# Two-layer transformer: differential attention, ramp-biased attention, feed-forward and routed experts

A Trainium2 kernel in raw Bass, and a series of changes to it. Each change is traced through the code, then its result is given.

For each of two batches the kernel runs a differential attention layer and a second attention layer of 16 heads taken in eight pairs, with feed-forward chunks and routed experts, all in one block of per-engine programs ordered by semaphores. Many float32 products are formed in three passes over high and low parts: usually ACT writes the high part, and DVE or Pool subtracts to get the low part. In the second attention, PE walks the tokens of `FIRST1`: `U` units project queries and keys, `V` units project values, and `a` pieces are scores for the row maxima of the first pair. SP copies the projected rows into the stacked buffers `KS` and `QS`, counted on `k_first`, `q_first`, `ks_in` and `qs_in`. The eight PSUM banks are shared by all these units, so each reuse rests on a count such as `u_lo`, `v1_done` or `a_used`.

## The inputs

The reference program's inputs, by name, type and shape:

~~~text
L0_attn_hidden_states: float32 [2, 1024, 256]
L0_attn_Wqkv_w: float32 [4096, 256]
L0_attn_Wqkv_b: float32 [4096]
L0_attn_lambda_q1: float32 [128]
L0_attn_lambda_k1: float32 [128]
L0_attn_lambda_q2: float32 [128]
L0_attn_lambda_k2: float32 [128]
L0_attn_subln_w: float32 [256]
L0_attn_out_w: float32 [256, 2048]
L0_attn_out_b: float32 [256]
L0_ffn_W1: float32 [1024, 256]
L0_ffn_W2: float32 [256, 1024]
L0_ffn_W3: float32 [1024, 256]
L1_attn_Wq: float32 [256, 256]
L1_attn_bq: float32 [256]
L1_attn_Wk: float32 [256, 256]
L1_attn_bk: float32 [256]
L1_attn_Wv: float32 [256, 256]
L1_attn_bv: float32 [256]
L1_attn_Wo: float32 [256, 256]
L1_attn_bo: float32 [256]
L1_ffn_w12: float32 [8, 256, 256]
L1_ffn_w3: float32 [8, 256, 128]
L1_ffn_router_w: float32 [8, 256]
L1_ffn_expert_bias: float32 [8]
L1_ffn_sw1: float32 [1024, 256]
L1_ffn_sw2: float32 [1024, 256]
L1_ffn_sw3: float32 [256, 1024]
~~~

## The kernel

This version passes the check below. Parts that the changes do not touch are left out, as marked.

~~~python
from contextlib import ExitStack
import numpy as np
import concourse.bass as bass
from concourse import mybir
F32 = mybir.dt.float32
F32R = mybir.dt.float32r
BF16 = mybir.dt.bfloat16
ACT = mybir.ActivationFunctionType
ALU = mybir.AluOpType
AX = mybir.AxisListType
P = 128
B, T, HID = 2, 1024, 256
NT = T // P
KC = HID // P
HALF = 512
EPS = 1e-5
D0 = 128
GROUPS0 = 4
HEADS0 = 8
E0 = 2 * D0
LAMBDA_INIT = float(0.8 - 0.6 * np.exp(-0.3 * 1))
SCALE0 = float(D0 ** -0.5)
PROJ0 = 2 * D0 + 2 * 2 * D0 + E0
UNITS0 = 12
SPLIT_STEPS = (8, 9, 10, 11)
STEPS0 = 2 * NT
HEADS1, D1 = 16, 16
SLOT1 = 64
LOW_K1 = 48
PAIRS1 = HEADS1 // 2
K_PAIRS, Q_PAIRS = 4, 3
STACK_LOADS = 8
FIRST_LOADS = 6
PIECES1 = 24
RING1 = 3
PT_COLS = 12 * 512
A_FREE = 1024
GROUPS_V, ROUNDS_V = 5, 2
MAX_ROW = 32
SCALE1 = float(D1 ** -0.5)
CH_F0, CH_SHARED, CH_ROUTED = 8, 8, 8
EXPERTS = 8
CHUNKS = CH_F0 + CH_SHARED + CH_ROUTED
QUAD = 4
FFN_COLS = 2 * KC * P + HID
def build(nc, d):
    with ExitStack() as ctx:
        program(nc, d, ctx)
def program(nc, d, ctx):
    def sem(name):
        return ctx.enter_context(nc.semaphore(name))
    def sb(name, shape, dt=F32, scope=ctx):
        return scope.enter_context(nc.sbuf_tensor(name, shape, dt))
    ps = [ctx.enter_context(nc.psum_tensor(f"ps{i}", [P, 2 * HALF], F32)) for i in range(4)]
    ring = [ps[0][:, 0:HALF], ps[0][:, HALF:], ps[1][:, 0:HALF], ps[1][:, HALF:]]
    xt_bank = [ps[2][:, 0:HALF], ps[2][:, HALF:], ps[3][:, 0:HALF], ps[3][:, HALF:]]
    X = sb("X", [P, NT, HID])
# ... lines 58 to 66 left out
    rbias = sb("rbias", [P, EXPERTS])
    first = sb("first", [P, EXPERTS])
    neglam = sb("neglam", [P, 1])
    Wa_raw = sb("Wa_raw", [P, KC, PROJ0])
# ... lines 71 to 90 left out
    with ExitStack() as s:
        O = sb("O", [P, NT, 4, E0], F32, s)
# ... lines 93 to 135 left out
    with ExitStack() as s:
# ... lines 137 to 142 left out
        LG = Hf[0]
        sc = sb("sc", [P, NT, EXPERTS], F32, s)
        sel = sb("sel", [P, NT, EXPERTS], F32, s)
        ta = sb("ta", [P, NT, EXPERTS], F32, s)
        tb = sb("tb", [P, NT, EXPERTS], F32, s)
        comb = sb("comb", [P, NT, EXPERTS], F32, s)[:]
        oh = sb("oh", [P, NT, EXPERTS], F32, s)[:]
        tm = sb("tm", [P, NT], F32, s)
    with ExitStack() as s:
        QK_h = sb("QK_h", [P, 4, T], F32R, s)
        QK_l = sb("QK_l", [P, 4, T], F32R, s)
        PT = sb("PT", [P, PT_COLS], F32, s)
        QS = sb("QS", [P, 2 * Q_PAIRS, T], F32R, s)
        KS = sb("KS", [P, K_PAIRS, T], F32R, s)
        nmax1 = sb("nmax1", [P, NT, 2], F32, s)
        nmax1_part = sb("nmax1_part", [P, 2, NT // 2, 2], F32, s)
        rsum1 = sb("rsum1", [P, 4, 4], F32, s)
        with ExitStack() as r:
            Wb_raw = sb("Wb_raw", [P, KC, 4 * P], F32, r)
            Wb_h = sb("Wb_h", [P, KC, 4 * P], F32R, r)
            Wb_l = sb("Wb_l", [P, KC, 4 * P], F32R, r)
            masked = sb("masked", [P, RING1, HALF], BF16, r)
        O1 = sb("O1", [P, NT, HID], F32, s)
        OTs = Wv_raw[:].rearrange("p a c n -> p (a c n)")[:, 0:HALF]
        O1T_h, O1T_l = QS[:, 0:KC], QS[:, KC:2 * KC]
    const_in = sem("const_in")
    w2_in = sem("w2_in")
    x_in = sem("x_in")
    out_done = sem("out_done")
    wa_in = sem("wa_in")
    ba_in = sem("ba_in")
    wo_in = sem("wo_in")
    w2_out = sem("w2_out")
    fw_in = [sem("fw_in0"), sem("fw_in1")]
    wb_in = sem("wb_in")
    wv_in = sem("wv_in")
    rw_in = sem("rw_in")
    pre_dve = sem("pre_dve")
    pre_act = sem("pre_act")
    pre_pe = sem("pre_pe")
    pre_hi = sem("pre_hi")
    w2_ready = sem("w2_ready")
    z_done = sem("z_done")
    ln_st = sem("ln_st")
    ln_ag = sem("ln_ag")
# ... lines 188 to 250 left out
    v1_mm = sem("v1_mm")
    v1_done = sem("v1_done")
    vb_done = sem("vb_done")
    wb_hi = sem("wb_hi")
    wb_lo = sem("wb_lo")
    ramp_in = sem("ramp_in")
    rows_ready = sem("rows_ready")
    rows_out = sem("rows_out")
    u_mm = sem("u_mm")
    u_hi = sem("u_hi")
    u_lo = sem("u_lo")
    ks_in = [sem(f"ks_in{i}") for i in range(K_PAIRS)]
    qs_in = [sem(f"qs_in{i}") for i in range(Q_PAIRS)]
    a_ready = sem("a_ready")
    a_used = sem("a_used")
    nm_both = sem("nm_both")
    nm_hi = sem("nm_hi")
    nm_lo = sem("nm_lo")
    nt_ps = sem("nt_ps")
    n_done = sem("n_done")
    t_ready = sem("t_ready")
    t_used = sem("t_used")
    pv1_done = sem("pv1_done")
    ots_done = sem("ots_done")
    o_ps = sem("o_ps")
    rs1_done = sem("rs1_done")
    k_first = sem("k_first")
    q_first = sem("q_first")
    o1_done = sem("o1_done")
    o1t_ps = sem("o1t_ps")
    o1t_hi = sem("o1t_hi")
    o1t_lo = sem("o1t_lo")
    y1_mm = sem("y1_mm")
    def pass3(pe, out, a_h, a_l, b_h, b_l, start, stop, **kw):
        nc.tensor.matmul(out, a_h, b_h, start=start, stop=False, **kw)
        nc.tensor.matmul(out, a_h, b_l, start=False, stop=False, **kw)
        return nc.tensor.matmul(out, a_l, b_h, start=False, stop=stop, **kw)
    def tile(i, n=P):
        return slice(i * n, (i + 1) * n)
    def key_span(i):
        w = (i + 1) * P
        return [(a, min(w, a + HALF)) for a in range(0, w, HALF)]
    def v_tiles(s):
        return (2 * s, 2 * s + 1) if s < 2 else (s + 2,) if s + 2 < NT else ()
    def out_bank(t, alone):
        return ps[2 if alone and t % 2 else 3][:, HALF:]
    def root_cols(a, half):
        return a.rearrange("p (h t) -> p h t", h=2)[:, :, tile(half, NT // 2)]
    def v_bank(t):
        return ps[3 - t % 2][:, HALF:HALF + E0]
    def tail0(last):
        u = [("u", i) for i in range(UNITS0)]
        if last:
            return [("t", STEPS0 - 2), ("v", STEPS0 - 3), ("t", STEPS0 - 1), ("v", STEPS0 - 2), ("r", 0), ("o", 0),
                    ("v", STEPS0 - 1)]
        return [("t", STEPS0 - 2), *u[0:2], ("v", STEPS0 - 3), *u[2:4], ("t", STEPS0 - 1), ("v", STEPS0 - 2), ("r", 0),
                *u[4:9], ("v", STEPS0 - 1), *u[9:10], ("r", 1), *u[10:]]
    def out0(s, late):
        t = 2 * (s - NT) + 1
        if s == NT - 1:
            return [] if late else [("t", 0)]
        if not NT <= s < NT + NT // 2:
            return []
        return [("t", i) for i in (t + late,) if i < NT] + [("y", t - 1 + late)]
    def bank1(i):
        return ps[i // 2][:, tile(i % 2, HALF)]
    def slot1(p):
        order = """a0 a1 t0 a2 a3 w4 a4 c0 a5 t1 a6 t2 a7 t3 a8 t4 a9 o0 t5 a10 v0 t6 m0 t7 a11 t8 a12
                   t9 a13 t10 a14 n0 a15 t11 t12 t13 a16 a17 v1 a18 t14 a19 t15 a20 t16 a21 t17 t18 a22
                   a23 t19 v2 t20 v3 t21 m1 t22 t23 n1""".split()
        tokens = [(x.rstrip("0123456789"), int(x.lstrip("abcdefghijklmnopqrstuvwxyz"))) for x in order]
        late = (("w", GROUPS_V - 1), ("c", 0), ("o", 0))
        if p == 0:
            return [t for t in tokens if t not in late]
        if p == PAIRS1 - 1:
            return [t for t in tokens if t[0] not in ("a", "m", "n")]
        return list(late) if p == PAIRS1 else tokens
    FIRST1 = [(x.rstrip("0123456789"), int(x.lstrip("abcdefghijklmnopqrstuvwxyzVU"))) for x in
              """U0 U1 V0 V1 V2 V3 U2 U3 U4 U5 a0 a1 a2 a3 U6 a4 a5 U7 a6 a7 m0 V4 V5 a8 a9 V6 V7 a10 a11 n0
                 a12 a13 a14 a15 a16 a17 a18 a19 a20 a21 a22 a23 m1 n1""".split()]
    def unit1_bank(n):
        return bank1(n // 4 * 4 + n % 2)
    def value1_bank(t):
        return bank1(2 + t // 4 * 4 + t % 2)[:, 0:HID]
    def unit1(n):
        return 2 * (n // 4) + n % 2, n // 2 % 2
    def quads(eng, n, body):
        if n > 2:
            with eng.Fori(0, n - 1) as q:
                body(q, False)
        else:
            body(0, False)
        body(n - 1, True)
    def a_piece(j):
        n, k = (j // 4, j % 4) if j < 8 else (j % 2, 4 + (j - 8) // 2)
        i, a = (k, 0) if k < 4 else (4 + (k - 4) // 2, (k - 4) % 2 * HALF)
        return n, i, a, min((i + 1) * P, a + HALF)
    def t_piece(j):
        kb, n, half = (j // 4, j // 2 % 2, j % 2) if j < 16 else (4 + (j - 16) // 2, j % 2, 1)
        return n, kb, half, max(half * HALF, kb * P), (half + 1) * HALF
    T_INDEX = {t_piece(j)[:3]: j for j in range(PIECES1)}
    def v_round(r):
        found = []
        for c in range(4):
            todo = [(kb, n, q) for kb in range(NT) for n, q in ((0, c), (1, 3 - c)) if kb <= 2 * q + 1]
            found.append((c, *todo[r]))
        return found
    def v_group(k):
        return [m for r in range(k * ROUNDS_V, (k + 1) * ROUNDS_V) for m in v_round(r)]
    def v_last(p, j):
        n, kb, half = t_piece(j)[:3]
        return GROUPS_V * p + max(k for k in range(GROUPS_V) for c, b_, n_, q in v_group(k) if (b_, n_, q // 2) == (kb, n, half))
    PT_AT, PT_FREE = {}, {}
    owner, at = {}, 0
    for p in range(PAIRS1):
        for j in range(PIECES1):
            a, z = t_piece(j)[3:]
            at = at if at + z - a <= PT_COLS else 0
            blocks = range(at // P, (at + z - a) // P)
            PT_AT[p, j] = at
            PT_FREE[p, j] = max((v_last(*owner[i]) for i in blocks if i in owner), default=None)
            owner.update((i, (p, j)) for i in blocks)
            at += z - a
    LN_B = 4 * NT
    UNITS_IT = UNITS0 + NT
    R_B = 20
    STORES = 4
    TAKES = NT // 2 * (EXPERTS + 1)
    CONSTS = 8
    FILLS = 9
    block = ctx.enter_context(nc.Block())
    @block.sync
    def _(sp):
        def load_wa(g):
            sp.dma_start(Wa_raw[:], d["wa"][g]).then_inc(wa_in, 16)
        def load_ba(g):
            sp.dma_start(ba[:], d["ba"][g]).then_inc(ba_in, 16)
            sp.dma_start(bva[:], d["bva"][g].partition_broadcast(P)).then_inc(ba_in, 16)
        def load_key_rows(b, p, cols, done):
            half, slot = p // 4, p % K_PAIRS
            for h in (2 * p, 2 * p + 1):
                at, heads = h % 2 * SLOT1, slice(h % 8 * D1, h % 8 * D1 + D1)
                for row, src in ((at, QK_h), (at + D1, QK_h), (at + LOW_K1, QK_l)):
                    sp.dma_start(KS[row:row + D1, slot, cols].bitcast(F32),
                                 src[heads, 2 * half + 1, cols].bitcast(F32)).then_inc(done, 16)
        def load_key_ramps(p, done):
            for h in (2 * p, 2 * p + 1):
                at = h % 2 * SLOT1 + MAX_ROW
                sp.dma_start(KS[at:at + 4, p % K_PAIRS].bitcast(F32), d["krows"][h]).then_inc(done, 16)
        def load_keys(b, p):
            if p == 0:
                sp.wait_ge(filled, FILLS * b + FILLS)
                sp.nop(nofuse=True)
            if p >= K_PAIRS:
                sp.wait_ge(t_ready, PIECES1 * (PAIRS1 * b + p - K_PAIRS + 1))
            load_key_ramps(p, ks_in[p % K_PAIRS] if p else k_first)
            if p == 0:
                load_query_ones(0, q_first)
                for h in range(2):
                    sp.wait_ge(u_lo, 8 * b + 2 * h + 2)
                    load_key_rows(b, p, tile(h, HALF), ks_in[0] if h else k_first)
                    load_query_rows(b, p, tile(h, HALF), qs_in[0] if h else q_first)
                return
            if p == 4:
                sp.wait_ge(u_lo, 8 * b + 8)
            load_key_rows(b, p, slice(0, T), ks_in[p % K_PAIRS])
            load_queries(b, p)
        def load_query_rows(b, p, cols, done):
            half, slot = p // 4, p % Q_PAIRS
            for h in (2 * p, 2 * p + 1):
                at, heads = h % 2 * SLOT1, slice(h % 8 * D1, h % 8 * D1 + D1)
                for row, src in ((at, QK_h), (at + D1, QK_l), (at + LOW_K1, QK_h)):
                    sp.dma_start(QS[row:row + D1, 2 * slot + h % 2, cols].bitcast(F32),
                                   src[heads, 2 * half, cols].bitcast(F32)).then_inc(done, 16)
        def load_query_ones(p, done):
            for h in range(2):
                at = h * SLOT1 + MAX_ROW
                sp.dma_start(QS[at:at + 4, 2 * (p % Q_PAIRS) + h].bitcast(F32), d["qrows"]).then_inc(done, 16)
        def load_first_queries(b, h):
            if h == 0:
                load_query_ones(0, q_first)
            sp.wait_ge(u_lo, 8 * b + 2 * h + 2)
            sp.nop(nofuse=True)
            load_query_rows(b, 0, tile(h, HALF), qs_in[0] if h else q_first)
        def load_queries(b, p):
            if p >= Q_PAIRS:
                sp.wait_ge(t_ready, PIECES1 * (PAIRS1 * b + p - Q_PAIRS + 1))
                sp.nop(nofuse=True)
            load_query_ones(p, qs_in[p % Q_PAIRS])
            if p == 4:
                sp.wait_ge(u_lo, 8 * b + 8)
                sp.nop(nofuse=True)
            load_query_rows(b, p, slice(0, T), qs_in[p % Q_PAIRS])
        def load_chunk(b, c, j, down):
            cc = b * CHUNKS + c
            sp.wait_ge(fw_lo, cc + 1)
            sp.dma_start(Fw_raw[j % 2][:, 0:2 * KC * P], d["fa"][c]).then_inc(fw_in[j % 2], 16)
            sp.dma_start(Fw_raw[j % 2][:, 2 * KC * P:], down).then_inc(fw_in[j % 2], 16)
        def load_x(b):
            sp.dma_start(Xn[:], d["x"][b].rearrange("(t p) n -> p t n", p=P)).then_inc(x_in, 16)
        sp.dma_start(w2a[:], d["w2"]).then_inc(w2_in, 16)
        sp.dma_start(hada_raw[:], d["hada"]).then_inc(w2_in, 16)
        sp.dma_start(ramp[:], d["ramp"]).then_inc(ramp_in, 16)
        load_x(0)
        for t, src in ((ident, "ident"), (mask_raw, "mask"), (bb, "bb"), (subln, "subln")):
            sp.dma_start(t[:], d[src]).then_inc(const_in, 16)
        for t, src in ((rows_bc, "rows"), (lam_in, "lam"), (rbias, "rbias"), (first, "first")):
            sp.dma_start(t[:], d[src].partition_broadcast(P)).then_inc(const_in, 16)
        load_wa(0)
        load_ba(0)
        sp.wait_ge(w2_ready, 4)
        sp.dma_start(d["w2s"].rearrange("c p n -> p c n"), w2b[:]).then_inc(w2_out, 16)
        sp.wait_ge(rows_ready, 3)
        for r in range(2):
            sp.dma_start(d["krows"][:, r], ones[:]).then_inc(rows_out, 16)
        sp.dma_start(d["krows"][:, 2:4], ramp_hl[:].bitcast(F32)).then_inc(rows_out, 16)
        sp.dma_start(d["qrows"][0:2], zeros[:]).then_inc(rows_out, 16)
        sp.dma_start(d["qrows"][2:4], ones[0:2]).then_inc(rows_out, 16)
        sp.wait_ge(w2_out, 16)
        sp.wait_ge(rows_out, 80)
        with sp.Fori(0, B) as b:
# ... lines 472 to 499 left out
            for q in range(STORES):
                sp.wait_ge(ln_done, LN_B * b + LN_B - NT + (q + 1) * (NT // STORES))
                t = slice(q * (NT // STORES), (q + 1) * (NT // STORES))
                sp.dma_start(d["out"][b].rearrange("(t p) n -> p t n", p=P)[:, t], X[:, t]).then_inc(out_done, 16)
        sp.wait_ge(out_done, 16 * STORES * B + 1)
    @block.tensor
    def _(pe):
# ... lines 507 to 519 left out
        def wait_xt(b, k, h=1):
            pe.wait_ge(xt_lo, LN_B // 2 * b + 4 * k + 2 * h + 2)
        def project0(it, u):
            if u == 0:
                pe.wait_ge(wa_lo, 4 * it + 4)
            if u < UNITS0:
# ... lines 526 to 528 left out
                for c in range(KC):
                    mm = pass3(pe, ring[u % 4], Wa_h[:, c, w], Wa_l[:, c, w], XT_h[:, c, n], XT_l[:, c, n],
                               c == 0, c == KC - 1)
            else:
                t, w = u - UNITS0, slice(UNITS0 // 2 * P, PROJ0)
                if t >= 2:
                    pe.wait_ge(pj_dve, UNITS_IT * it + u - 1)
# ... lines 536 to 547 left out
        def out_product(it, t):
# ... lines 549 to 551 left out
            for c in range(4):
                mm = pass3(pe, ring[t % 2 * 2 + 1][:, 0:HID], OT_h[t % 2][:, c, :], OT_l[t % 2][:, c, :], Wo_h[:, c, :],
                           Wo_l[:, c, :], c == 0, c == 3)
            mm.then_inc(y_mm, 1)
        def attn0_group(b, g, out, last):
# ... lines 557 to 565 left out
            def scores(n):
                h, i = n // NT, n % NT
                if out and n == NT + NT // 2:
                    pe.wait_ge(y_added, 3 * NT * b + NT * g)
                if n == 0:
# ... lines 571 to 616 left out
            for kind, n in tail0(last):
                if kind == "u":
                    if n % 2 == 0 and n < 4:
                        pe.wait_ge(exp_done[n // 2], STEPS0 * it + STEPS0)
                    project0(it + 1, n)
# ... lines 622 to 649 left out
        def down(b, c, j, expert=None):
            cc = b * CHUNKS + c
            w = slice(2 * KC * P, FFN_COLS)
            for t in range(NT):
                if t % 4 == 0:
                    pe.wait_ge(h_lo, 2 * cc + t // 4 + 5)
                if expert is not None and t % 2 == 0:
                    pe.wait_ge(y_taken, TAKES * b + NT // 2 * (expert + 1) + t // 2 + 1)
                mm = pass3(pe, ring[t // 2][:, tile(t % 2, HID)], H_h[j % 2][:, tile(t)], H_l[j % 2][:, tile(t)],
                           Fw_h[j][:, w], Fw_l[j][:, w], expert is not None, True, skip_group_check=True)
                if t in (1, 3, 5):
                    mm.then_inc(y_bank, 1)
            mm.then_inc(down_mm, 1)
        def ffn(b, layer, c0, shared, routed):
            def body(q, last, expert=None):
                for j in range(QUAD):
                    c = q * QUAD + (c0 + j)
                    if not (last and j == QUAD - 1):
                        gate_up(b, c + 1, (j + 1) % QUAD)
                    if j == 0 and expert is None:
                        pe.wait_ge(y_zero, 3 * b + 2 * layer + 1)
                    down(b, c, j, None if expert is None else expert + j)
# ... lines 672 to 680 left out
        def values1(b, t):
            if t == 0:
                pe.wait_ge(wv_lo, b + 1)
            if t % 4 >= 2:
                pe.wait_ge(v1_done, NT * b + t - 1)
            for c in range(KC):
                mm = pass3(pe, value1_bank(t), XT_h[:, c, tile(t)], XT_l[:, c, tile(t)], Wv_h[:, 0, c, :],
                           Wv_l[:, 0, c, :], c == 0, c == KC - 1)
            mm.then_inc(v1_mm, 1)
        def project1(b, n):
            if n == 0:
                pe.wait_ge(wb_lo, b + 1)
            if n % 4 >= 2:
                pe.wait_ge(u_lo, 8 * b + n - 1)
            r, h = unit1(n)
            w, x = tile(r // 2 + r % 2 * 2), tile(h, HALF)
            for c in range(KC):
                mm = pass3(pe, unit1_bank(n), Wb_h[:, c, w], Wb_l[:, c, w], XT_h[:, c, x], XT_l[:, c, x], c == 0, c == KC - 1)
            mm.then_inc(u_mm, 1)
        def score_piece(b, p, j):
            n, i, a, z = a_piece(j)
            if p == j == 0:
                for done in (k_first, q_first):
                    pe.wait_ge(done, 16 * STACK_LOADS * (b + 1))
            if j == (0 if p else 8):
                for ring, done in ((K_PAIRS, ks_in), (Q_PAIRS, qs_in)):
                    first = FIRST_LOADS if p % ring == 0 else STACK_LOADS
                    batch = first + STACK_LOADS * (len(range(p % ring, PAIRS1, ring)) - 1)
                    pe.wait_ge(done[p % ring], 16 * (batch * b + first + STACK_LOADS * (p // ring)))
            if p == 0 and j < RING1:
                pe.wait_ge(*((u_lo, 8 * b + 3), (u_lo, 8 * b + 4), (v1_done, NT * b + 3))[j])
            pe.wait_ge(a_used, PIECES1 * (PAIRS1 * b + p) + j + 1 - RING1 + A_FREE)
            mm = nc.tensor.matmul(bank1(j % RING1)[:, 0:z - a], QS[:, 2 * (p % Q_PAIRS) + n, tile(i)],
                                  KS[:, p % K_PAIRS, a:z], start=True, stop=True)
            mm.then_inc(a_ready, 1)
        def max_rows(b, p, half):
            G = PAIRS1 * b + p
            pe.wait_ge(nm_lo, 2 * G + half + 1)
            if half == 0 and p == 0:
                pe.wait_ge(v1_done, NT * b + NT)
            if half == 1:
                pe.wait_ge(n_done, 4 * G + 2)
            elif p >= 2:
                pe.wait_ge(o1_done, G - 1)
            for i in range(4):
                mm = nc.tensor.transpose(bank1(7)[:, tile(i)], nmax1_cols[:, 4 * half + i, :].bitcast(F32), ident[:])
            mm.then_inc(nt_ps, 1)
        def attn1_pair(b, p):
            G = PAIRS1 * b + p
            def score_piece_t(j):
                n, kb, half, a, z = t_piece(j)
                if j in (0, 1, 3):
                    pe.wait_ge(n_done, 4 * G + (1, 3, 3, 4)[j])
                if p == 0 and j < RING1:
                    pe.wait_ge(*((v1_done, NT * b + 4), (u_lo, 8 * b + 7), (u_lo, 8 * b + 8))[j])
                pe.wait_ge(t_used, PIECES1 * G + j + 1)
                bank, base = bank1(RING1 + j % RING1), z - HALF
                mm = nc.tensor.matmul(bank[:, a - base:], KS[:, p % K_PAIRS, tile(kb)], QS[:, 2 * (p % Q_PAIRS) + n, a:z],
                                      start=True, stop=True)
                if a == kb * P:
# ... lines 741 to 743 left out
            def weigh_values(p, k):
                G = PAIRS1 * b + p
                last = max(T_INDEX[n, kb, q // 2] for c, kb, n, q in v_group(k))
                pe.wait_ge(t_used, PIECES1 * G + last + 1 + RING1)
                if k == 0:
                    pe.wait_ge(ots_done, G + 1)
                if k == 0 and p == 0:
                    pe.wait_ge(vb_done, NT * b + NT)
                for c, kb, n, q in v_group(k):
                    cut = P if kb == 2 * q + 1 else 0
                    j = T_INDEX[n, kb, q // 2]
                    at = PT_AT[p, j] + q * 2 * P - t_piece(j)[3]
                    mm = nc.tensor.matmul(bank1(6)[32 * c:32 * c + 32, n * 2 * P + cut:(n + 1) * 2 * P],
                                          Vs[:, kb, 2 * p + n, :], PT[:, at + cut:at + 2 * P], start=kb == 0 and n == 0, stop=True,
                                          skip_group_check=True, tile_position=(0, 32 * c))
                mm.then_inc(pv1_done, 1)
# ... lines 760 to 781 left out
        def attn1_out(b):
# ... lines 783 to 789 left out
            for t in range(NT):
                pe.wait_ge(o1t_lo, 4 * b + t // 2 + 1)
                for c in range(KC):
                    mm = pass3(pe, ring[t // 2][:, tile(t % 2, HID)], O1T_h[:, c, tile(t)], O1T_l[:, c, tile(t)],
                               Wv_h[:, 1, c, :], Wv_l[:, 1, c, :], c == 0, c == KC - 1)
                mm.then_inc(y1_mm, 1)
# ... lines 796 to 852 left out
    def _(act):
        def x_parts(b, k, h):
            for j in (2 * h, 2 * h + 1):
                act.wait_ge(xt_ps, LN_B // 2 * b + 4 * k + j + 1)
                nc.scalar.copy(XT_h[:, :, tile(j, 2 * P)], xt_bank[j].rearrange("p (c n) -> p c n", c=KC)).then_inc(xt_hi, 1)
        def ln_sqrt(b, k, h):
            act.wait_ge(ln_ag, LN_B * b + NT * k + 4 * h + 4)
            nc.scalar.activation(sd[:, tile(h, 4)], mv[:, tile(h, 4), 1], ACT.Sqrt, bias=eps_col[:]).then_inc(ln_sd, 1)
        def split_wa(it, i):
            if i == 0:
                act.wait_ge(wa_in, 16 * it + 16)
                q = slice(2 * D0, UNITS0 // 2 * D0)
                nc.scalar.mul(Wa_raw[:, :, q], Wa_raw[:, :, q], SCALE0).then_inc(wa_scaled, 1)
                act.wait_ge(wa_scaled, it + 1)
            part = (slice(None), i // 2, tile(i % 2, PROJ0 // 2))
            nc.scalar.copy(Wa_h[part], Wa_raw[part]).then_inc(wa_hi, 1)
        def scale_ba(it):
            act.wait_ge(ba_in, 32 * it + 32)
            nc.scalar.mul(ba[:, 2:6], ba[:, 2:6], SCALE0).then_inc(ba_scaled, 1)
            act.wait_ge(ba_scaled, it + 1)
        def take0(it, u):
            if u < UNITS0:
                act.wait_ge(pj_mm, UNITS_IT * it + u + 1)
                dst = K_h[:, u // 2, tile(u % 2, HALF)] if u < 4 else \
                    Q_h[:, (u - 4) // 4, (u - 4) // 2 % 2, tile(u % 2, HALF)]
                nc.scalar.activation(dst, ring[u % 4], ACT.Identity, bias=ba[:, u // 2:u // 2 + 1]).then_inc(pj_hi, 1)
        def out_root(it, half):
            act.wait_ge(or_var, 2 * it + half + 1)
            nc.scalar.activation(root_cols(orms[:, 1], half), root_cols(orms[:, 0], half), ACT.Sqrt).then_inc(or_act, 1)
        def out_high(it, t, alone=False):
            if t >= 2:
                act.wait_ge(y_mm, NT * it + t - 1)
            act.wait_ge(ot_ps, NT * it + t + 1)
            nc.scalar.copy(OT_h[t % 2][:], out_bank(t, alone).rearrange("p (c n) -> p c n", c=4)).then_inc(ot_hi, 1)
        def attn0_group(b, g, out, last):
            it = b * GROUPS0 + g
            def project_out(s, late):
                for kind, t in out0(s, late) if out else ():
                    if kind == "t":
                        out_high(it - 1, t)
            def high(n):
                w = (n % NT + 1) * P
                act.wait_ge(pt_ps, STEPS0 * it + n + 1)
                if n >= 2:
                    act.wait_ge(pv_done, STEPS0 * it + n - 1)
                nc.scalar.copy(PT_h[n % 2][:, 0:w], ps[2][:, 0:w]).then_inc(pt_hi, 1)
            def squares(n):
                act.wait_ge(o_done, STEPS0 * it + n + 1)
                act.wait_ge(sq_done, STEPS0 * it + n + 1)
                nc.scalar.activation(sq_junk[:].unsqueeze(1), O[:, n % NT, bass.ds(g % 2 * 2 + n // NT, 1), :], ACT.Square,
                                     accum_out=ssq[:, bass.ds(g % 2 * STEPS0 + n, 1)]).then_inc(sq_done, 1)
            for s in range(STEPS0):
# ... lines 905 to 909 left out
                for m, e in ((0, E1[s % 2]), (1, E2[s % 2])):
                    if m == 1 and s != NT:
                        project_out(s, 0)
                    act.wait_ge(nmax_ready[m], STEPS0 * it + s + 1)
# ... lines 914 to 953 left out
        def ffn_split(b, c, j):
            cc = b * CHUNKS + c
            act.wait_ge(fw_in[j % 2], b * (CHUNKS * 16) + (c + (2 - j % 2)) * 16)
            nc.scalar.copy(Fw_h[j][:], Fw_raw[j % 2][:]).then_inc(fw_hi, 1)
        def ffn(b, c0, chunks):
            def body(q, last):
                for j in range(QUAD):
                    c = q * QUAD + (c0 + j)
                    cc = b * CHUNKS + c
                    if not (last and j == QUAD - 1):
                        ffn_split(b, c + 1, (j + 1) % QUAD)
                    act.wait_ge(down_mm, cc + 1)
# ... lines 966 to 972 left out
        def split_wb(it):
            act.wait_ge(wb_in, 16 * it + 16)
            nc.scalar.copy(Wb_h[:], Wb_raw[:]).then_inc(wb_hi, 1)
        def project1(b, n):
            r, h = unit1(n)
            act.wait_ge(u_mm, 8 * b + n + 1)
            nc.scalar.activation(QK_h[:, r, tile(h, HALF)], unit1_bank(n), ACT.Identity, bias=bb[:, r:r + 1]).then_inc(u_hi, 1)
        def max_rows(b, p, half):
            act.wait_ge(nt_ps, 2 * (PAIRS1 * b + p) + half + 1)
            for n in range(2):
                rows = slice(n * SLOT1 + MAX_ROW, n * SLOT1 + MAX_ROW + 2)
                nc.scalar.copy(QS[rows, 2 * (p % Q_PAIRS) + n, tile(half, HALF)], bank1(7)[rows]).then_inc(n_done, 1)
        def attn1_pair(b, p):
            G = PAIRS1 * b + p
            for kind, n in slot1(p):
                if kind == "t":
                    _, kb, half, a, z = t_piece(n)
                    at = a - (z - HALF)
                    if PT_FREE[p, n] is not None:
                        act.wait_ge(pv1_done, GROUPS_V * PAIRS1 * b + PT_FREE[p, n] + 1)
                    act.wait_ge(t_ready, PIECES1 * G + n + 1)
                    nc.scalar.activation(PT[:, PT_AT[p, n]:PT_AT[p, n] + z - a], bank1(RING1 + n % RING1)[:, at:], ACT.Exp,
                                         scale=SCALE1).then_inc(t_used, 1)
                elif kind == "n":
# ... lines 997 to 1000 left out
        def attn1_out(b):
            for j in range(NT // 2):
                act.wait_ge(o1t_ps, 4 * b + j + 1)
                nc.scalar.copy(O1T_h[:, :, tile(j, 2 * P)],
                               xt_bank[j].rearrange("p (c n) -> p c n", c=KC)).then_inc(o1t_hi, 1)
        def router(b):
            act.wait_ge(lg_t, b + 1)
            nc.scalar.activation(ta[:], ps[1][:].rearrange("p (t n) -> p t n", t=NT)[:, :, 0:EXPERTS], ACT.Exp,
                                 scale=-1.0).then_inc(sig_exp, 1)
# ... lines 1010 to 1020 left out
        with act.Fori(0, B) as b:
# ... lines 1022 to 1038 left out
            for kind, n in FIRST1:
# ... lines 1040 to 1043 left out
                elif kind == "V":
                    act.wait_ge(v1_mm, NT * b + n + 1)
                    nc.scalar.copy(Vs[:, n, :, 0:D1], value1_bank(n).rearrange("p (h e) -> p h e", h=HEADS1)).then_inc(v1_done, 1)
                elif kind == "n":
                    max_rows(b, 0, n)
# ... lines 1049 to 1064 left out
    def _(dve):
        def x_parts(b, k, h):
            for j in (2 * h, 2 * h + 1):
                dve.wait_ge(xt_hi, LN_B // 2 * b + 4 * k + j + 1)
                n = tile(j, 2 * P)
                nc.vector.tensor_tensor(XT_l[:, :, n], xt_bank[j].rearrange("p (c n) -> p c n", c=KC),
                                        XT_h[:, :, n].bitcast(F32), ALU.subtract).then_inc(xt_lo, 1)
        def residual(b, k, t, y):
            return nc.vector.tensor_tensor(X[:, t, :], y, X[:, t, :], ALU.add)
        def stats(b, k, t):
            dve.wait_ge(z_done, LN_B * b + NT * k + t + 1)
            nc.vector.bn_stats(st[:, t, :], X[:, t, :]).then_inc(ln_st, 1)
        def moments(b, k, h):
            dve.wait_ge(ln_st, LN_B * b + NT * k + 4 * h + 4)
            dve.nop(nofuse=True)
            for t in range(4 * h, 4 * h + 4):
                nc.vector.bn_aggr(mv[:, t, :], st[:, t, :]).then_inc(ln_ag, 1)
# ... lines 1082 to 1104 left out
        def take0(it, u):
            h, l = (K_h, K_l) if u < 4 else (Q_h, Q_l)
            at = (slice(None), u // 2) if u < 4 else (slice(None), (u - 4) // 4, (u - 4) // 2 % 2)
            at += (tile(u % 2, HALF),)
            dve.wait_ge(pj_hi, UNITS0 * it + u + 1)
            nc.vector.scalar_tensor_tensor(out=l[at], in0=ring[u % 4], scalar=ba[:, u // 2:u // 2 + 1],
                                           in1=h[at].bitcast(F32), op0=ALU.add,
                                           op1=ALU.subtract).then_inc(pj_dve, 1)
        def out_mean(it, g, half):
            dve.wait_ge(sq_done, STEPS0 * it + (STEPS0 if half else STEPS0 - NT // 2) + 1)
            nc.vector.tensor_scalar(root_cols(orms[:, 0], half), root_cols(ssq[:, bass.ds(g % 2 * STEPS0, STEPS0)], half),
                                    1.0 / E0, EPS, ALU.mult, ALU.add).then_inc(or_var, 1)
        def out_rstd(it, half):
            dve.wait_ge(or_act, 2 * it + half + 1)
            nc.vector.reciprocal(root_cols(orstd[:], half), root_cols(orms[:, 1], half)).then_inc(or_done, 1)
            dve.wait_ge(or_done, 2 * it + half + 1)
        def out_normalise(it, g, t):
            if t >= 2:
                dve.wait_ge(ot_ps, NT * it + t - 1)
            for h in range(2):
                ins = nc.vector.tensor_scalar(On[t % 2][:, h:h + 1, :], O[:, t, bass.ds(g % 2 * 2 + h, 1), :],
                                              orstd[:, h * NT + t:h * NT + t + 1], None, ALU.mult)
            ins.then_inc(on_done, 1)
        def out_low(it, t, alone=False):
            dve.wait_ge(ot_hi, NT * it + t + 1)
            nc.vector.tensor_tensor(OT_l[t % 2][:], out_bank(t, alone).rearrange("p (c n) -> p c n", c=4),
                                    OT_h[t % 2][:].bitcast(F32), ALU.subtract).then_inc(ot_lo, 1)
        def attn0_group(b, g, out, last):
            it = b * GROUPS0 + g
            def project_out(s, late):
                for kind, t in out0(s, late) if out else ():
# ... lines 1136 to 1139 left out
                    else:
                        dve.wait_ge(y_mm, NT * (it - 1) + t + 1)
                        nc.vector.tensor_tensor(X[:, t, :], ring[t % 2 * 2 + 1][:, 0:HID], X[:, t, :],
                                                ALU.add).then_inc(y_added, 1)
            def mix(n):
# ... lines 1145 to 1150 left out
            def low(n):
                w = (n % NT + 1) * P
                dve.wait_ge(pt_hi, STEPS0 * it + n + 1)
                nc.vector.tensor_tensor(PT_l[n % 2][:, 0:w], ps[2][:, 0:w], PT_h[n % 2][:, 0:w].bitcast(F32),
                                        ALU.subtract).then_inc(pt_lo, 1)
            def output(n):
                dve.wait_ge(pv_done, STEPS0 * it + n + 1)
                nc.vector.tensor_scalar(O[:, n % NT, bass.ds(g % 2 * 2 + n // NT, 1), :],
                                        ps[3][:, 0:E0].unsqueeze(1), rsum[:, n % 8, 0:1], None,
                                        ALU.mult).then_inc(o_done, 1)
# ... lines 1161 to 1209 left out
        def zero_outputs(layer):
            nc.vector.memset(ps[0][:], 0.0)
            nc.vector.memset(ps[1][:], 0.0).then_inc(y_zero, 2 if layer else 1)
# ... lines 1213 to 1220 left out
        def wait_down(b, c, t):
            if t < 6:
                dve.wait_ge(y_bank, 3 * CHUNKS * b + 3 * c + 1 + t // 2)
            else:
                dve.wait_ge(down_mm, b * CHUNKS + c + 3)
        def out_tile(t):
            return ring[t // 2][:, tile(t % 2, HID)]
        def ffn(b, c0, chunks):
            with dve.Fori(0, chunks // QUAD) as q:
                for j in range(QUAD):
                    gated(b, q * QUAD + (c0 + j), j)
        def weigh_expert(b, e, t):
            nc_x = X[:, t, :]
            return nc.vector.scalar_tensor_tensor(out=nc_x, in0=out_tile(t), scalar=comb[:, t, e:e + 1], in1=nc_x,
                                                  op0=ALU.mult, op1=ALU.add)
# ... lines 1236 to 1248 left out
        def routed_out(b, c_last):
            add_norm(b, 3, lambda t: wait_down(b, c_last, t) if t % 2 == 0 else None,
                     lambda t: weigh_expert(b, EXPERTS - 1, t))
        def ffn_out(b, c_last):
            add_norm(b, 1, lambda t: wait_down(b, c_last, t) if t % 2 == 0 else None,
                     lambda t: residual(b, 1, t, out_tile(t)))
        def project1(b, n):
            r, h = unit1(n)
            dve.wait_ge(u_hi, 8 * b + n + 1)
            nc.vector.scalar_tensor_tensor(out=QK_l[:, r, tile(h, HALF)], in0=unit1_bank(n), scalar=bb[:, r:r + 1],
                                           in1=QK_h[:, r, tile(h, HALF)].bitcast(F32), op0=ALU.add,
                                           op1=ALU.subtract).then_inc(u_lo, 1)
        def row_max(G, j):
            n, i, a, z = a_piece(j)
# ... lines 1263 to 1282 left out
        def attn1_pair(b, p):
            G = PAIRS1 * b + p
# ... lines 1285 to 1313 left out
        def router(b):
# ... lines 1315 to 1319 left out
            def then(ins):
                done[0] += 1
                ins.then_inc(rt_dve, 1)
                dve.wait_ge(rt_dve, R_B * b + done[0])
            def over_e(a):
                return a[:].unsqueeze(2).to_broadcast([P, NT, EXPERTS])
            def over_t(a):
                return a[:].unsqueeze(1).to_broadcast([P, NT, EXPERTS])
            def pick_first_best(vals, tmp, dst):
                then(nc.vector.tensor_reduce(tm[:], vals, AX.X, ALU.max))
                then(nc.vector.tensor_tensor(tmp, vals, over_e(tm), ALU.is_equal))
                then(nc.vector.tensor_tensor(tmp, tmp, over_t(first), ALU.mult))
                then(nc.vector.tensor_reduce(tm[:], tmp, AX.X, ALU.max))
                then(nc.vector.tensor_tensor(dst, tmp, over_e(tm), ALU.is_equal))
# ... lines 1334 to 1358 left out
        nc.vector.tensor_copy(hada[:], hada_raw[:]).then_inc(pre_dve, 1)
        nc.vector.tensor_copy(w2_h[:], src[:]).then_inc(pre_hi, 1)
        dve.wait_ge(pre_hi, 1)
        nc.vector.tensor_tensor(w2_l[:], src[:], w2_h[:].bitcast(F32), ALU.subtract).then_inc(pre_dve, 1)
        dve.wait_ge(const_in, CONSTS * 16)
        nc.vector.memset(eps_col[:], EPS).then_inc(pre_dve, 1)
# ... lines 1365 to 1417 left out
    def _(pool):
        def low(dst, full, high):
            return nc.gpsimd.tensor_tensor(dst, full, high.bitcast(F32), ALU.subtract)
        def split_wa(it, i):
            pool.wait_ge(wa_hi, 4 * it + i + 1)
            part = (slice(None), i // 2, tile(i % 2, PROJ0 // 2))
            low(Wa_l[part], Wa_raw[part], Wa_h[part]).then_inc(wa_lo, 1)
# ... lines 1425 to 1451 left out
        def ffn_split(b, c, j):
            pool.wait_ge(fw_hi, b * CHUNKS + c + 1)
            low(Fw_l[j][:], Fw_raw[j % 2][:], Fw_h[j][:]).then_inc(fw_lo, 1)
# ... lines 1455 to 1466 left out
        def attn0_out(b):
            for t in range(2, NT):
                out_normalise(b, t)
            ffn_split(b, 0, 0)
        def add_bias(src, row):
            nc.gpsimd.tensor_tensor(X[:], src[:], rows_bc[:, row, :].unsqueeze(1).to_broadcast([P, NT, HID]),
                                    ALU.add).then_inc(xb_done, 1)
# ... lines 1474 to 1488 left out
        def split_wb(it):
            pool.wait_ge(wb_hi, it + 1)
            low(Wb_l[:], Wb_raw[:], Wb_h[:]).then_inc(wb_lo, 1)
# ... lines 1492 to 1503 left out
        with pool.Fori(0, B) as b:
# ... lines 1505 to 1518 left out
            for n in range(NT):
                pool.wait_ge(v1_done, NT * b + n + 1)
                values = Vs[:, n, :, 0:D1]
                nc.gpsimd.tensor_tensor(values, values, rows_bc[:, 2, :].rearrange("p (h e) -> p h e", h=HEADS1),
# ... lines 1523 to 1530 left out
def kernel(**inputs):
# ... lines 1532 to 1535 left out
    def rows(w):
        return w.T.reshape(-1, P, w.shape[0]).transpose(1, 0, 2)
# ... lines 1538 to 1551 left out
    def chunks(gate, up):
        return [np.concatenate([rows(g).reshape(P, -1), rows(u).reshape(P, -1)], axis=1)
                for g, u in zip(gate.reshape(-1, P, HID), up.reshape(-1, P, HID))]
# ... lines 1555 to 1581 left out
    d = {k[3:]: nc.dram_tensor(k, v.shape, F32, kind="ExternalInput").ap() for k, v in arrays.items()}
    d["out"] = nc.dram_tensor("out", (B, T, HID), F32, kind="ExternalOutput").ap()
    d["w2s"] = nc.dram_tensor("w2s", (CH_F0, P, HID), F32, kind="Internal").ap()
    d["krows"] = nc.dram_tensor("krows", (HEADS1, 4, T), F32, kind="Internal").ap()
    d["qrows"] = nc.dram_tensor("qrows", (4, T), F32, kind="Internal").ap()
# ... lines 1587 to 1590 left out
~~~

## The check

Each version is built for the chip and then run in the instruction-level simulator with its race detector on. The run must end, and the outputs must be finite and agree with the reference within bounds. A version can fail by a data race (a PSUM bank conflict among them), a semaphore race, a deadlock, NaN or inf, wrong values, a read of memory that it has not written, or a refusal by the build. The simulator fills memory that was never written with NaN and refuses most reads of bytes that still belong to an earlier tile.

## Change 1, to the kernel above

~~~diff
--- before.py
+++ after.py
@@ -326,7 +326,7 @@
             return [t for t in tokens if t[0] not in ("a", "m", "n")]
         return list(late) if p == PAIRS1 else tokens
     FIRST1 = [(x.rstrip("0123456789"), int(x.lstrip("abcdefghijklmnopqrstuvwxyzVU"))) for x in
-              """U0 U1 V0 V1 V2 V3 U2 U3 U4 U5 a0 a1 a2 a3 U6 a4 a5 U7 a6 a7 m0 V4 V5 a8 a9 V6 V7 a10 a11 n0
+              """U0 U1 V0 V1 V2 V3 U2 U3 U4 U5 U6 U7 a0 a1 V4 a2 a3 V5 a4 a5 V6 a6 a7 V7 m0 a8 a9 a10 a11 n0
                  a12 a13 a14 a15 a16 a17 a18 a19 a20 a21 a22 a23 m1 n1""".split()]
     def unit1_bank(n):
         return bank1(n // 4 * 4 + n % 2)
@@ -707,8 +707,8 @@
                     first = FIRST_LOADS if p % ring == 0 else STACK_LOADS
                     batch = first + STACK_LOADS * (len(range(p % ring, PAIRS1, ring)) - 1)
                     pe.wait_ge(done[p % ring], 16 * (batch * b + first + STACK_LOADS * (p // ring)))
-            if p == 0 and j < RING1:
-                pe.wait_ge(*((u_lo, 8 * b + 3), (u_lo, 8 * b + 4), (v1_done, NT * b + 3))[j])
+            if p == 0 and j == 2:
+                pe.wait_ge(v1_done, NT * b + 3)
             pe.wait_ge(a_used, PIECES1 * (PAIRS1 * b + p) + j + 1 - RING1 + A_FREE)
             mm = nc.tensor.matmul(bank1(j % RING1)[:, 0:z - a], QS[:, 2 * (p % Q_PAIRS) + n, tile(i)],
                                   KS[:, p % K_PAIRS, a:z], start=True, stop=True)
~~~

The change reorders the tokens of `FIRST1` so that `U6` and `U7` precede `a0` and `V4` to `V7` each follow two of `a0` to `a7`, and it drops the `u_lo` waits in `score_piece`. Two things are to be checked: whether `a0` and `a1` write their banks only after `U2` and `U3` have been read out, and whether `V4` to `V7` and `max_rows` still take banks 6 and 7 in guarded order.

`unit1_bank` puts `U2` in bank 0 and `U3` in bank 1, where `a0` and `a1` write. ACT reads a unit first; DVE waits `u_hi` for it, reads the bank again and increments `u_lo`. On PE, `project1` waits for `u_lo` of `8 * b + n - 1` when `n % 4 >= 2`: 8b + 5 at `U6`, 8b + 6 at `U7`. Both now precede `a0`, and the reads of `U2` and `U3` are counts 8b + 3 and 8b + 4. The dropped waits are covered, and `a2` keeps `v1_done` for `V2` in bank 2.

`V4` to `V7` take banks 6, 7, 6, 7. Ahead of them `U2` and `U3` multiply `XT_l` columns 512 to 1023, which DVE writes while emptying `xt_bank[2]` and `xt_bank[3]`, those two banks. `V6` waits for `v1_done` of 8b + 5 and `V7` for 8b + 6, the copies of `V4` and `V5`. `max_rows`, at `n0`, waits for `NT * b + NT`, all eight copies, and no `V` token comes later. Each bank is read out before its next matmul.

Verdict: it passes the check.

Result: the version passed the check.

## Change 2, on top of change 1

~~~diff
--- before.py
+++ after.py
@@ -30,7 +30,7 @@
 PAIRS1 = HEADS1 // 2
 K_PAIRS, Q_PAIRS = 4, 3
 STACK_LOADS = 8
-FIRST_LOADS = 6
+FIRST_LOADS = 2 + 6 + 6
 PIECES1 = 24
 RING1 = 3
 PT_COLS = 12 * 512
@@ -161,8 +161,8 @@
             Wb_raw = sb("Wb_raw", [P, KC, 4 * P], F32, r)
             Wb_h = sb("Wb_h", [P, KC, 4 * P], F32R, r)
             Wb_l = sb("Wb_l", [P, KC, 4 * P], F32R, r)
-            masked = sb("masked", [P, RING1, HALF], BF16, r)
         O1 = sb("O1", [P, NT, HID], F32, s)
+        masked = sb("masked", [P, RING1, HALF], F32, s)
         OTs = Wv_raw[:].rearrange("p a c n -> p (a c n)")[:, 0:HALF]
         O1T_h, O1T_l = QS[:, 0:KC], QS[:, KC:2 * KC]
     const_in = sem("const_in")
@@ -274,8 +274,6 @@
     ots_done = sem("ots_done")
     o_ps = sem("o_ps")
     rs1_done = sem("rs1_done")
-    k_first = sem("k_first")
-    q_first = sem("q_first")
     o1_done = sem("o1_done")
     o1t_ps = sem("o1t_ps")
     o1t_hi = sem("o1t_hi")
@@ -386,61 +384,61 @@
         def load_ba(g):
             sp.dma_start(ba[:], d["ba"][g]).then_inc(ba_in, 16)
             sp.dma_start(bva[:], d["bva"][g].partition_broadcast(P)).then_inc(ba_in, 16)
-        def load_key_rows(b, p, cols, done):
+        def load_key_rows(b, p, cols):
             half, slot = p // 4, p % K_PAIRS
             for h in (2 * p, 2 * p + 1):
                 at, heads = h % 2 * SLOT1, slice(h % 8 * D1, h % 8 * D1 + D1)
                 for row, src in ((at, QK_h), (at + D1, QK_h), (at + LOW_K1, QK_l)):
                     sp.dma_start(KS[row:row + D1, slot, cols].bitcast(F32),
-                                 src[heads, 2 * half + 1, cols].bitcast(F32)).then_inc(done, 16)
-        def load_key_ramps(p, done):
+                                 src[heads, 2 * half + 1, cols].bitcast(F32)).then_inc(ks_in[slot], 16)
+        def load_key_ramps(p):
             for h in (2 * p, 2 * p + 1):
                 at = h % 2 * SLOT1 + MAX_ROW
-                sp.dma_start(KS[at:at + 4, p % K_PAIRS].bitcast(F32), d["krows"][h]).then_inc(done, 16)
+                sp.dma_start(KS[at:at + 4, p % K_PAIRS].bitcast(F32), d["krows"][h]).then_inc(ks_in[p % K_PAIRS], 16)
         def load_keys(b, p):
             if p == 0:
                 sp.wait_ge(filled, FILLS * b + FILLS)
                 sp.nop(nofuse=True)
             if p >= K_PAIRS:
                 sp.wait_ge(t_ready, PIECES1 * (PAIRS1 * b + p - K_PAIRS + 1))
-            load_key_ramps(p, ks_in[p % K_PAIRS] if p else k_first)
+            load_key_ramps(p)
             if p == 0:
-                load_query_ones(0, q_first)
+                load_query_ones(0)
                 for h in range(2):
                     sp.wait_ge(u_lo, 8 * b + 2 * h + 2)
-                    load_key_rows(b, p, tile(h, HALF), ks_in[0] if h else k_first)
-                    load_query_rows(b, p, tile(h, HALF), qs_in[0] if h else q_first)
+                    load_key_rows(b, p, tile(h, HALF))
+                    load_query_rows(b, p, tile(h, HALF))
                 return
             if p == 4:
                 sp.wait_ge(u_lo, 8 * b + 8)
-            load_key_rows(b, p, slice(0, T), ks_in[p % K_PAIRS])
+            load_key_rows(b, p, slice(0, T))
             load_queries(b, p)
-        def load_query_rows(b, p, cols, done):
+        def load_query_rows(b, p, cols):
             half, slot = p // 4, p % Q_PAIRS
             for h in (2 * p, 2 * p + 1):
                 at, heads = h % 2 * SLOT1, slice(h % 8 * D1, h % 8 * D1 + D1)
                 for row, src in ((at, QK_h), (at + D1, QK_l), (at + LOW_K1, QK_h)):
                     sp.dma_start(QS[row:row + D1, 2 * slot + h % 2, cols].bitcast(F32),
-                                   src[heads, 2 * half, cols].bitcast(F32)).then_inc(done, 16)
-        def load_query_ones(p, done):
+                                   src[heads, 2 * half, cols].bitcast(F32)).then_inc(qs_in[slot], 16)
+        def load_query_ones(p):
             for h in range(2):
                 at = h * SLOT1 + MAX_ROW
-                sp.dma_start(QS[at:at + 4, 2 * (p % Q_PAIRS) + h].bitcast(F32), d["qrows"]).then_inc(done, 16)
+                sp.dma_start(QS[at:at + 4, 2 * (p % Q_PAIRS) + h].bitcast(F32), d["qrows"]).then_inc(qs_in[p % Q_PAIRS], 16)
         def load_first_queries(b, h):
             if h == 0:
-                load_query_ones(0, q_first)
+                load_query_ones(0)
             sp.wait_ge(u_lo, 8 * b + 2 * h + 2)
             sp.nop(nofuse=True)
-            load_query_rows(b, 0, tile(h, HALF), qs_in[0] if h else q_first)
+            load_query_rows(b, 0, tile(h, HALF))
         def load_queries(b, p):
             if p >= Q_PAIRS:
                 sp.wait_ge(t_ready, PIECES1 * (PAIRS1 * b + p - Q_PAIRS + 1))
                 sp.nop(nofuse=True)
-            load_query_ones(p, qs_in[p % Q_PAIRS])
+            load_query_ones(p)
             if p == 4:
                 sp.wait_ge(u_lo, 8 * b + 8)
                 sp.nop(nofuse=True)
-            load_query_rows(b, p, slice(0, T), qs_in[p % Q_PAIRS])
+            load_query_rows(b, p, slice(0, T))
         def load_chunk(b, c, j, down):
             cc = b * CHUNKS + c
             sp.wait_ge(fw_lo, cc + 1)
@@ -699,14 +697,12 @@
             mm.then_inc(u_mm, 1)
         def score_piece(b, p, j):
             n, i, a, z = a_piece(j)
-            if p == j == 0:
-                for done in (k_first, q_first):
-                    pe.wait_ge(done, 16 * STACK_LOADS * (b + 1))
-            if j == (0 if p else 8):
+            if j == 0 or p == 0 and j == 8:
                 for ring, done in ((K_PAIRS, ks_in), (Q_PAIRS, qs_in)):
                     first = FIRST_LOADS if p % ring == 0 else STACK_LOADS
                     batch = first + STACK_LOADS * (len(range(p % ring, PAIRS1, ring)) - 1)
-                    pe.wait_ge(done[p % ring], 16 * (batch * b + first + STACK_LOADS * (p // ring)))
+                    loads = first + STACK_LOADS * (p // ring) - (6 if p == j == 0 else 0)
+                    pe.wait_ge(done[p % ring], 16 * (batch * b + loads))
             if p == 0 and j == 2:
                 pe.wait_ge(v1_done, NT * b + 3)
             pe.wait_ge(a_used, PIECES1 * (PAIRS1 * b + p) + j + 1 - RING1 + A_FREE)
~~~

The change drops `k_first` and `q_first`, counts all first-pair loads on `ks_in[0]` and `qs_in[0]`, and makes `masked` an F32 buffer allocated after `O1`. Two things are to be checked: whether every `masked` write comes after the last read of any `Wb_l` bytes beneath it, and whether the count awaited at `a0` can be reached only by the first-half loads.

`Wb_raw`, `Wb_h` and `Wb_l` took 4096 bytes per partition each in the closed scope, so `O1`'s 8192 bytes cover the first two and `masked` starts on `Wb_l`. Only `project1` matmuls read `Wb_l`, and `U7` precedes `a0` on PE; a row maximum needs a finished score piece. That place holds.

The first pair issues 14 key loads on `ks_in[0]`: 2 ramps, 6 rows for `h = 0` and 6 for `h = 1`. At `a0`, `loads` is 14 - 6 = 8, so PE waits for 128 in the first batch. Between the two row groups SP waits only for `u_lo` of 8b + 4, which DVE reaches without any of these loads having landed. All 14 can be in flight, worth 224.

The Trainium skill's DMA page says a load's 16 increments come from engines that finish independently, so a later load on the same semaphore can fill an earlier one's count. Second-half rows can complete the 128 while first-half rows are missing, and `a0` then reads stale `KS`. `qs_in[0]`, awaited next, has the same flaw.

Verdict: it fails with a semaphore race.

Result: the version failed with a semaphore race.

~~~text
SemaphoreRace: PE (I-15381) waits for semaphore $198 ks_in0 >= 128, which can be met by SP (I-220) (incremented it to 16), SP (I-221) (incremented it to 32), SP (I-229) (incremented it to 48), SP (I-230) (incremented it to 64), SP (I-231) (incremented it to 80), SP (I-232) (incremented it to 96), SP (I-233) (incremented it to 112), SP (I-234) (incremented it to 128) and also by SP (I-232) (incremented it to 96), SP (I-233) (incremented it to 112), SP (I-234) (incremented it to 128), SP (I-244) (incremented it to 144), SP (I-245) (incremented it to 160), SP (I-246) (incremented it to 176), SP (I-247) (incremented it to 192), SP (I-248) (incremented it to 208): on hardware the wait may pass after either.
~~~

## Change 3, to the kernel above

~~~diff
--- before.py
+++ after.py
@@ -161,8 +161,8 @@
             Wb_raw = sb("Wb_raw", [P, KC, 4 * P], F32, r)
             Wb_h = sb("Wb_h", [P, KC, 4 * P], F32R, r)
             Wb_l = sb("Wb_l", [P, KC, 4 * P], F32R, r)
-            masked = sb("masked", [P, RING1, HALF], BF16, r)
         O1 = sb("O1", [P, NT, HID], F32, s)
+        masked = sb("masked", [P, RING1, HALF], F32, s)
         OTs = Wv_raw[:].rearrange("p a c n -> p (a c n)")[:, 0:HALF]
         O1T_h, O1T_l = QS[:, 0:KC], QS[:, KC:2 * KC]
     const_in = sem("const_in")
@@ -326,7 +326,7 @@
             return [t for t in tokens if t[0] not in ("a", "m", "n")]
         return list(late) if p == PAIRS1 else tokens
     FIRST1 = [(x.rstrip("0123456789"), int(x.lstrip("abcdefghijklmnopqrstuvwxyzVU"))) for x in
-              """U0 U1 V0 V1 V2 V3 U2 U3 U4 U5 a0 a1 a2 a3 U6 a4 a5 U7 a6 a7 m0 V4 V5 a8 a9 V6 V7 a10 a11 n0
+              """U0 U1 V0 V1 V2 V3 U2 U3 U4 U5 U6 U7 a0 a1 V4 a2 a3 V5 a4 a5 V6 a6 a7 V7 m0 a8 a9 a10 a11 n0
                  a12 a13 a14 a15 a16 a17 a18 a19 a20 a21 a22 a23 m1 n1""".split()]
     def unit1_bank(n):
         return bank1(n // 4 * 4 + n % 2)
~~~

The change makes `masked` an F32 buffer allocated after `O1` outside the inner scope, and moves `U6`, `U7` and `V4` to `V7` earlier in `FIRST1`. Two things are to be checked: whether every write of `masked` comes after the last `project1` matmul that reads `Wb_l` bytes beneath it, and whether each PSUM bank in the new order is read out before its next matmul.

`Wb_raw`, `Wb_h` and `Wb_l` take 4096 bytes per partition each; once their scope closes, `O1`'s 8192 bytes cover the first two and the 6144 of `masked` start on `Wb_l`. All eight `U` tokens now precede `a0`. The Trainium skill's TensorE page states that matmuls start and complete in program order, so a piece counted on `a_ready` means `U7` has finished with `Wb_l`. A row maximum, which fills `masked`, needs such a piece. Before the next batch writes `Wb_l`, `Wb_raw` and `Wb_h` are refilled; both lie under `O1` in the kernel above too, so their refill already follows `O1`'s last read, and `O1` needs every row maximum.

Banks 0 and 1 pass to `U2` and `U3` on `u_lo` 8b + 1 and 8b + 2, then to `a0` and `a1` on 8b + 3 and 8b + 4. Bank 2 passes from `V2` to `a2` on `v1_done` 8b + 3; from `a3` on, `a_used` covers piece j - 3. `U6` and `U7` take banks 4 and 5 on `u_lo` 8b + 5 and 8b + 6. `V6` and `V7` take banks 6 and 7 on `v1_done` 8b + 5 and 8b + 6, and `max_rows` takes bank 7 on 8b + 8. `V4` and `V5` find banks 6 and 7 emptied, because `U2` and `U3` before them multiply the `XT_l` columns that DVE writes while emptying those banks. Every read-out is awaited.

Verdict: it passes the check.

Result: the version passed the check.

## Change 4, on top of change 3

~~~diff
--- before.py
+++ after.py
@@ -161,8 +161,8 @@
             Wb_raw = sb("Wb_raw", [P, KC, 4 * P], F32, r)
             Wb_h = sb("Wb_h", [P, KC, 4 * P], F32R, r)
             Wb_l = sb("Wb_l", [P, KC, 4 * P], F32R, r)
+            masked = sb("masked", [P, RING1, HALF], BF16, r)
         O1 = sb("O1", [P, NT, HID], F32, s)
-        masked = sb("masked", [P, RING1, HALF], F32, s)
         OTs = Wv_raw[:].rearrange("p a c n -> p (a c n)")[:, 0:HALF]
         O1T_h, O1T_l = QS[:, 0:KC], QS[:, KC:2 * KC]
     const_in = sem("const_in")
~~~

The change returns `masked` to BF16 and to the inner scope, allocated after `Wb_l`, and leaves the order of `FIRST1` as it was. Two things are to be checked: whether the bytes of `masked` stay clear of `O1` and of `Wb_l` while each is in use, and whether row maxima taken with a BF16 `masked` keep the outputs within bounds.

Inside the inner scope `Wb_raw`, `Wb_h` and `Wb_l` take 4096 bytes per partition each, so `masked`, 3 * 512 BF16 values or 3072 bytes, occupies 12288 to 15360 of that scope and shares nothing with `Wb_l`. `O1` is allocated once the scope has closed: `NT * HID` F32 values, 8192 bytes, which end where `Wb_l` began, 4096 bytes short of `masked`. `OTs`, `O1T_h` and `O1T_l` are views of `Wv_raw` and `QS` and allocate nothing.

The row maximum only sets the softmax shift. ACT's `max_rows` copies two rows of it into `QS` at `MAX_ROW`, and the matmul of `KS` with `QS` in `score_piece_t` adds that shift to every score of a query before `ACT.Exp`. Rounding is monotone, so even a maximum rounded to eight significant bits would keep the exponent range tame. The factor left over is common to all exponentials of that query and divides out with their sum. The outputs keep their accuracy.

Verdict: it passes the check.

Result: the version passed the check.

## Change 5, on top of change 1

~~~diff
--- before.py
+++ after.py
@@ -161,8 +161,8 @@
             Wb_raw = sb("Wb_raw", [P, KC, 4 * P], F32, r)
             Wb_h = sb("Wb_h", [P, KC, 4 * P], F32R, r)
             Wb_l = sb("Wb_l", [P, KC, 4 * P], F32R, r)
-            masked = sb("masked", [P, RING1, HALF], BF16, r)
         O1 = sb("O1", [P, NT, HID], F32, s)
+        masked = sb("masked", [P, RING1, HALF], F32, s)
         OTs = Wv_raw[:].rearrange("p a c n -> p (a c n)")[:, 0:HALF]
         O1T_h, O1T_l = QS[:, 0:KC], QS[:, KC:2 * KC]
     const_in = sem("const_in")
~~~

The change turns `masked` from BF16 into F32 and allocates it after `O1` in the outer scope instead of after `Wb_l` in the inner one. Two things are to be checked: whether the last `project1` matmul reading `Wb_l` ends before `masked` is first written, and whether the next batch's `split_wb` writes `Wb_l` only after the last use of `masked`.

`masked` now needs 3 * 512 * 4 = 6144 bytes per partition. `O1`'s 8192 bytes cover `Wb_raw` and `Wb_h`, 4096 each, so `masked` begins on `Wb_l` and ends at 14336, inside the 15360 that the inner scope had taken. `U0` to `U7` all precede `a0` in `FIRST1`. DVE's subtract for `U7` waits for `u_hi` of 8b + 8, and ACT's read for `u_mm` of 8b + 8, which the last matmul on `Wb_l` raises. Matmuls complete in program order, so a finished `a` piece, which a row maximum needs, also comes after that matmul.

For the next batch, Pool's `split_wb` waits for `wb_hi`, which follows ACT's copy of `Wb_raw` into `Wb_h`. Both lie under `O1`, so the version it starts from already has their refill ordered behind `O1`'s last read. `slot1` gives pair 7 no `a` token; its pieces are reduced a slot earlier. Its part of `O1` comes from `weigh_values`, which waits for `t_used`; those pieces wait for `n_done`, and `max_rows` for `nm_lo`, which needs the maxima. `masked` is idle by then.

Verdict: it passes the check.

Result: the version passed the check.

## Change 6, on top of change 5

~~~diff
--- before.py
+++ after.py
@@ -326,7 +326,7 @@
             return [t for t in tokens if t[0] not in ("a", "m", "n")]
         return list(late) if p == PAIRS1 else tokens
     FIRST1 = [(x.rstrip("0123456789"), int(x.lstrip("abcdefghijklmnopqrstuvwxyzVU"))) for x in
-              """U0 U1 V0 V1 V2 V3 U2 U3 U4 U5 U6 U7 a0 a1 V4 a2 a3 V5 a4 a5 V6 a6 a7 V7 m0 a8 a9 a10 a11 n0
+              """U0 U1 V0 V1 V2 V3 U2 U3 U4 U5 a0 a1 a2 a3 U6 a4 a5 U7 a6 a7 m0 V4 V5 a8 a9 V6 V7 a10 a11 n0
                  a12 a13 a14 a15 a16 a17 a18 a19 a20 a21 a22 a23 m1 n1""".split()]
     def unit1_bank(n):
         return bank1(n // 4 * 4 + n % 2)
~~~

The change puts the tokens of `FIRST1` in another order, with `a0` to `a3` ahead of `U6`, `a4` and `a5` ahead of `U7`, and `V4` to `V7` after `m0`. Two things are to be checked: whether `a0` and `a1` write their banks only after `U2` and `U3` are read out, and whether `masked` is written only after the last `project1` read of `Wb_l`.

Bank 0 holds `U2` and then `a0`. ACT reads `U2` into `QK_h`, then DVE reads it and raises `u_lo` to 8b + 3. Ahead of `a0` PE now has, of the `U` tokens, only `U0` to `U5`: `U2` waits for `u_lo` of 8b + 1, `U3` for 8b + 2, and `U4` and `U5`, with `n % 4` of 0 and 1, for none. `k_first` and `q_first` stand for loads that SP issues having waited for no more than 8b + 2. `score_piece` has no `u_lo` wait, and the 8b + 5 of `U6` comes after `a3`. So `a0` writes bank 0 with ACT's read of `U2` unordered against it. The Trainium skill's PSUM page says the hardware does not arbitrate such a pair. `a1` has the same gap to `U3`.

`masked` starts on `Wb_l`, 8192 bytes into the freed scope. The row maxima of `a1` and `a3` write there with `U6` and `U7` still to read `Wb_l`, a second fault. It is met later, since a row maximum needs the very matmul of `a0` that conflicts in bank 0.

Verdict: it fails with a data race.

Result: the version failed with a data race.

~~~text
PsumBankConflict: PSUM bank conflict (core 0): PE WRITE(ps0) and the earlier Activation READ(ps0) both use PSUM bank 0, partitions 0-31, and nothing orders them: the earlier instruction is Activation instruction #480 and engine PE is only synchronized with Activation instructions through #479. Two engines may not access one 2048-byte PSUM bank within the same 32-partition quadrant at the same time, reads included and whether or not their bytes overlap (here partitions 0-127 on Activation and 0-127 on PE): the bank is one single-ported RAM per partition and the hardware does not arbitrate. On trn2 the NEFF runs to completion and NRT reports TRAINIUM_NC_ERROR_TYPE_PSUM_COLLISION (NRT_EXEC_COMPLETED_WITH_ERR, code 1004), a colliding read can return corrupted data and a colliding Activation or DVE write is mostly dropped; measured for every pairing of a PE write, an Activation read or write and a DVE read or write in one block, clean across quadrants and across banks. Order the two with a semaphore wait, or put them on different banks. (neuron-cc's scheduler fences such pairs, in a pass concourse does not run; Tile serializes the accesses to each PSUM bank.)
[cut]
~~~
